# A change to a kernel

A Trainium2 kernel in raw Bass for eight cores. Each change is traced through the code before it is run; then its result is given, and at the end why.

## The inputs

From the reference program:

~~~python
kernel_name = 'mk_seq_preln_d1_jaxref_r4_9e2440'
~~~

The reference program's inputs, by name, type and shape, before any split over the cores:

~~~text
L0_attn_x: float32 [2, 1024, 512]
L0_attn_wq: float32 [512, 512]
L0_attn_wk: float32 [512, 128]
L0_attn_wv: float32 [512, 128]
L0_attn_wo: float32 [512, 512]
L0_ffn_gate_W_packed: int32 [4096, 256]
L0_ffn_gate_scales: float32 [4096, 16]
L0_ffn_up_W_packed: int32 [4096, 256]
L0_ffn_up_scales: float32 [4096, 16]
L0_ffn_down_W_packed: int32 [512, 2048]
L0_ffn_down_scales: float32 [512, 128]
~~~

## The kernel

This version passes the check below. Parts that the changes do not touch are left out, as marked.

~~~python
from contextlib import ExitStack
import concourse.bass as bass
import numpy as np
from concourse import mybir
F32 = mybir.dt.float32
F32R = mybir.dt.float32r
BF16 = mybir.dt.bfloat16
FP8 = mybir.dt.float8e5
I32 = mybir.dt.int32
U32 = mybir.dt.uint32
U8 = mybir.dt.uint8
ALU = mybir.AluOpType
ACT = mybir.ActivationFunctionType
AX_X = mybir.AxisListType.X
P = 128
CORES = 8
B, T, D = 2, 1024, 512
HEADS, KV_HEADS, HD = 16, 4, 32
REP = HEADS // KV_HEADS
KV = KV_HEADS * HD
MLP, QBLOCK = 4096, 32
DC = D // P
BANK = 512
EPS = 1e-5
MASKED = -1e30
GELU_C, GELU_A = 0.7978845608028654, 0.044715
SHARE = CORES // B
OWN = T // SHARE
OWN_TILES = OWN // P
# ... lines 30 to 44 stand in the diff
        def sem(name):
            return ctx.enter_context(nc.semaphore(name))
        def sems(prefix, names):
            return (sem(prefix + n) for n in names.split())
        def in_scope(scope):
            return lambda name, cols, dt=F32: scope.enter_context(nc.sbuf_tensor(name, [P, cols], dt))
        sb = in_scope(ctx)
        x_own = sb("x_own", OWN_TILES * D)
# ... lines 53 to 59 stand in the diff
        neg_mean = sb("neg_mean", TILES)
        var_eps = sb("var_eps", TILES)
        rstd = sb("rstd", TILES)
        minus_half = sb("minus_half", 1)
        neg_part = [sb(f"neg_part{r}", REP * OWN_TILES) for r in range(4)]
        neg_max = [sb(f"neg_max{r}", REP) for r in range(4)]
        max_parts = [sb(f"max_parts{r}", REP * 2, F32R) for r in range(4)]
        xn = [sb(f"xn{r}", D) for r in range(2)]
        lhs_hi = [sb(f"lhs_hi{r}", D, F32R) for r in range(2)]
        lhs_lo = [sb(f"lhs_lo{r}", D, F32R) for r in range(2)]
        attn = [sb(f"attn{r}", D) for r in range(OWN_TILES)]
# ... lines 71 to 73 left out
        signs = sb("signs", 3 * PADDED, U32)
        high_bits = sb("high_bits", 3 * PADDED, U32)
        values = [sb(f"values{r}", 2 * WORDS // 4, U32) for r in range(VALUES)]
# ... lines 77 to 86 stand in the diff
            q_stack = [q_stacks[u // 2][:, u % 2 * REP * P:(u % 2 + 1) * REP * P]
                       for u in range(OWN_TILES * KV_HEADS)]
            with ExitStack() as scope_a:
                sb = in_scope(scope_a)
                x_keys = sb("x_keys", KEY_TILES * D)
# ... lines 92 to 94 left out
                rope = sb("rope", TILES * ROPE_W)
# ... lines 96 to 99 left out
            with ExitStack() as scope_b:
                sb = in_scope(scope_b)
                wo_hi, wo_lo = sb("wo_hi", DC * D, F32R), sb("wo_lo", DC * D, F32R)
                with ExitStack() as scope_wo:
                    wo_raw = in_scope(scope_wo)("wo_raw", DC * D)
# ... lines 105 to 118 stand in the diff
        psum = ctx.enter_context(nc.psum_tensor("psum", [P, 8 * BANK], F32))
        def bank(n, cols=BANK, at=0):
            return psum[:, n * BANK + at:n * BANK + at + cols]
        own_dma, rope_dma, mask_dma, wo_dma = sems("", "own_dma rope_dma mask_dma wo_dma")
        w_dma = [sem("w_kv_dma"), sem("w_q_dma")]
        keys_dma = [sem(f"keys_dma{n}") for n in range(KEY_TILES)]
        codes_dma = [sem(f"codes_dma{r}") for r in range(2)]
        gu_s_dma = [sem(f"gu_s_dma{r}") for r in range(2)]
# ... lines 127 to 143 stand in the diff
        d_gate, d_up, d_square, d_inner, d_tanh, d_gelu, d_y, d_y_hi, d_y_lo, d_down, d_sum, d_out = sems(
            "d_", "gate up square inner tanh gelu y y_hi y_lo down sum out")
        def wait(eng, semaphore, value):
            if value > 0:
                eng.wait_ge(semaphore, value)
        def f32(ap):
            return ap.bitcast(F32)
        def heads_of(ap, n):
            return ap.rearrange("p (h d) -> p h d", h=n)
# ... lines 153 to 155 left out
        tiles = [(False, n) for n in range(BEFORE_OWN)] + [(True, n) for n in range(OWN_TILES)] + [
            (False, n) for n in range(BEFORE_OWN, KEY_TILES)]
        def tile_at(i):
            return tiles[i] if 0 <= i < TILES else (None, None)
        def rows_of(own, n):
            return (x_own if own else x_keys)[:, n * D:(n + 1) * D]
        def rope_of(own, n):
            return (n if own else OWN_TILES + n) * ROPE_W
        def w_piece(buf, own):
            return buf[:, 0:DC * D] if own else buf[:, DC * D:DC * (D + 2 * KV)]
        def w_chunk(buf, own, c):
# ... lines 167 to 173 stand in the diff
        UNITS = OWN_TILES * KV_HEADS
        A_XN, A_XT, A_HI, A_LO, A_PROJ, A_ROPE, A_ROT, A_V = 0, 1, 1, 1, 2, 3, 3, 3
# ... lines 176 to 186 left out
        for u in range(UNITS):
            qt = unit(u)[0]
            parts, used = [], 0
            for kb in range(KEY_TILES // OWN_TILES * (qt + 1)):
                skip = max(0, STEP * (kb - KEY_TILES // OWN_TILES * qt))
                cols = REP * (P - skip)
                if used + cols > BANK:
                    chunks.append((u, tuple(parts)))
                    parts, used = [], 0
                parts.append((kb, skip, used))
                used += cols
            chunks.append((u, tuple(parts)))
        CHUNKS = len(chunks)
        FIRST = [min(j for j, (v, _) in enumerate(chunks) if v == u) for u in range(UNITS)]
        LAST = [max(j for j, (v, _) in enumerate(chunks) if v == u) for u in range(UNITS)]
        def chunk_cols(j):
# ... lines 203 to 209 stand in the diff
            piece_slot.insert(0, int(np.floor(at)))
            at -= 1 / RATES[unit(u)[0]]
        LEAD_B = -piece_slot[0]
        maxima_at = {FIRST[u] - LEAD_MAXIMA: u for u in range(UNITS)}
        C_AT, C_PROJ, C_X, C_XN, C_XT, C_LAST = 1, 3, 4, 5, 6, 7
        c_base = [LAST[(t + 1) * KV_HEADS - 1] + LAG_SCALED for t in range(OWN_TILES)]
        C_PARTS = [(0, 0, KV_HEADS, c_base[0]), (1, 0, 2, FIRST[UNITS - 1] - 1), (1, 2, 3, LAST[UNITS - 2] + LAG_SCALED),
                   (1, 3, 4, c_base[1])]
        def c_parts(j, lag):
            return [n for n, (_, _, _, at) in enumerate(C_PARTS) if at + lag == j]
# ... lines 220 to 234 left out
        items = []
        for j in SLOTS_B:
            items += [(j, "piece", n, (b_part_max, n + 1)) for n in pieces_at(j)]
            if j in maxima_at:
                items.append((j, "maxima", maxima_at[j], (b_mt_sb, maxima_at[j] + 1)))
            if j - LAG_OUT_PS in LAST:
# ... lines 241 to 247 stand in the diff
        free_banks = [(0, (a_xt_lo, TILES)), (1, (a_xt_lo, TILES)), (2, (a_rope, TILES - 1))]
        place_of, joined = {}, False
        for j, kind, n, free in items:
            if not joined and j + START_B >= SLOTS_A.stop:
                free_banks.insert(0, (7, (a_kt_sb, KEY_TILES)))
                joined = True
            place_of[kind, n] = free_banks.pop(0)
            if (kind, n) != ("c_proj", OWN_TILES - 1):
                free_banks.append((place_of[kind, n][0], free))
        def item_bank(kind, n):
# ... lines 258 to 271 stand in the diff
        def value_columns(q, m):
            return values[q % VALUES][:, m * 2 * P:(m + 1) * 2 * P].bitcast(FP8)
        def scale_columns(src, m):
            return src[:, m * 2 * P:(m + 1) * 2 * P].unsqueeze(1).broadcast_to([P, 4, 2 * P])
# ... lines 276 to 279 left out
        def weight_slot(q, m):
            return w32[weight_order(q, m) % W_RING]
# ... lines 282 to 287 left out
        GATE, UP, UNPACKED, GU_SCALES, DN_SCALES = (0, 1), 2, 3, 4, 5
        block = ctx.enter_context(nc.Block())
        @block.sync
        def _(sp):
# ... lines 292 to 301 left out
            sp.dma_start(mask_q[:], mask_q_in.bitcast(BF16)).then_inc(mask_dma, 16)
            sp.dma_start(mask_k[:], mask_k_in.bitcast(BF16)).then_inc(mask_dma, 16)
            for n in range(BEFORE_OWN, KEY_TILES):
                load_keys(n)
            sp.dma_start(dn_s[:], dn_scales_in).then_inc(dn_s_dma, 16)
# ... lines 307 to 316 stand in the diff
                    sp.wait_ge(a_k_parts, KEY_TILES)
                    sp.wait_ge(a_rope, TILES)
                    sp.dma_start(wo_raw[:].rearrange("p (c n) -> p c n", c=DC),
                                 wo_in.rearrange("(c p) n -> p c n", p=P)).then_inc(wo_dma, 16)
            for t in range(OWN_TILES):
                sp.wait_ge(d_out, t + 1)
                sp.dma_start(out[t * P:(t + 1) * P, :], rows_of(True, t)).then_inc(out_dma, 16)
            sp.wait_ge(out_dma, 16 * OWN_TILES)
        @block.gpsimd
        def _(pool):
            pool.memset(minus_half[:], -0.5).then_inc(pool_consts, 1)
            pool.memset(ident[:], 0.0).then_inc(pool_consts, 1)
            pool.memset(ident_bf[:], 0.0).then_inc(pool_consts, 1)
            for r in range(2):
                pool.memset(f32(k_parts[r][:].rearrange("p (g c) -> p g c", g=KV_HEADS)[:, :, 0:HD]), 0.0
# ... lines 332 to 340 stand in the diff
                            ).then_inc(pool_consts, 1)
            for m in (ident[:], ident_bf[:]):
                pool.affine_select(out=m, in_=m, compare_op=ALU.not_equal, fill=1.0, base=0,
# ... lines 344 to 351 stand in the diff
                                   ALU.add).then_inc(veps_sem, 1)
                pool.wait_ge(veps_sem, n + 1)
                pool.tensor_tensor(rstd[:, n:n + 1], var_eps[:, n:n + 1], minus_half[:],
                                   ALU.pow).then_inc(rstd_sem, 1)
            def phase_a(j):
                if j < TILES:
                    pool.wait_ge(a_mean, j + 1)
                    pool.tensor_scalar(neg_mean[:, j:j + 1], mean_var[:, 2 * j:2 * j + 1], -1.0, None,
                                       ALU.mult).then_inc(a_neg_mean, 1)
# ... lines 361 to 369 left out
                if own is not None:
                    r, heads = i % 2, HEADS if own else KV_HEADS
                    dst = q_nat[n] if own else k_nat[n % 2]
# ... lines 373 to 390 left out
            def maximum_parts(n):
                u, _, c = pieces[n]
                maximum = maxima_of(u)[:, :, 0]
                if c > 0:
                    maximum = neg_max[u % 4][:]
                    pool.wait_ge(b_max, u - KV_HEADS + 1)
                else:
                    pool.wait_ge(b_part_max, n + 1)
                wait(pool, b_mt_ps, u - 3)
# ... lines 400 to 402 left out
                pool.tensor_tensor(both[:, :, 1], maximum, f32(both[:, :, 0]), ALU.subtract).then_inc(b_max_parts, 1)
            def phase_b(j):
                if 0 <= (c := j - WO_AT - 1) < DC:
# ... lines 406 to 416 stand in the diff
                if (t := c_tile(j, C_X)) is not None:
                    inverse_deviation(t, c_mean, c_veps, c_rstd)
# ... lines 419 to 425 left out
            pool.wait_ge(c_xt_lo, OWN_TILES)
            for i in range(GROUPS):
# ... lines 428 to 434 left out
                pool.tensor_tensor(act_lo[i % 2][:], y_buf[i % 2][:], f32(act_hi[i % 2][:]),
                                   ALU.subtract).then_inc(d_y_lo, 1)
        @block.scalar
        def _(act):
# ... lines 439 to 441 left out
            def w_high(own, c):
                act.wait_ge(w_dma[own], 16 if own else 32)
                act.activation(w_chunk(w_hi, own, c), w_chunk(w_raw, own, c), ACT.Copy).then_inc(w_hi_done[own], 1)
            def phase_a(j):
                i = j - A_V
                own, n = tile_at(i)
                if own is False:
# ... lines 449 to 455 stand in the diff
                    act.activation(k_stack[:].rearrange("p (g t) -> p g t", g=KV_HEADS)[:, :, n * P:(n + 1) * P],
                                   bank(6 + n % 2).rearrange("p (g t) -> p g t", g=KV_HEADS),
                                   ACT.Copy).then_inc(a_kt_sb, 1)
                own, n = tile_at(j - A_K_HI)
                if own is False:
                    act.wait_ge(a_rotated, j - A_K_HI + 1)
                    wait(act, a_kt_ps, n - 1)
                    slots = k_parts[n % 2][:].rearrange("p (g s d) -> p g s d", g=KV_HEADS, s=4)
                    act.activation(slots[:, :, 1:3, :], heads_of(k_nat[n % 2][:], KV_HEADS).unsqueeze(2)
                                   .broadcast_to([P, KV_HEADS, 2, HD]), ACT.Copy).then_inc(a_k_hi, 1)
# ... lines 466 to 495 left out
            def scales(q):
                act.wait_ge(gu_s_dma[q % 2], 16 * (q // 2 + 1))
                wait(act, w_full, weight_order(q - 1, 1) + 1)
                act.activation(bank(GU_SCALES), gu_s[q % 2][:], ACT.Copy, scale=CODE_SCALE).then_inc(s_scale, 1)
            def weight_high(q, m):
                act.wait_ge(w_full, weight_order(q, m) + 1)
                wait_part_free(act, q, m)
                act.activation(high_part(q, m), weight_slot(q, m)[:], ACT.Copy).then_inc(w_hi_part, 1)
            def phase_b(j):
                if 0 <= (c := j - WO_AT) < DC:
                    act.wait_ge(wo_dma, 16)
                    act.activation(wo_chunk(wo_hi, c), wo_chunk(wo_raw, c), ACT.Copy).then_inc(wo_hi_done, 1)
                if j - 1 in maxima_at:
                    u = maxima_at[j - 1]
# ... lines 510 to 542 stand in the diff
                if j in SLOTS_A:
                    phase_a(j)
# ... lines 545 to 550 stand in the diff
                if i > 0:
                    weight_high(i, 2)
# ... lines 553 to 555 left out
                wait(act, d_y_lo, i - 1)
# ... lines 557 to 560 left out
                act.activation(y[:], y[:], ACT.Tanh, scale=GELU_C * GELU_A).then_inc(d_tanh, 1)
# ... lines 562 to 569 left out
        def _(dve):
# ... lines 571 to 575 left out
            def phase_a(j):
# ... lines 577 to 585 left out
                if own is not None:
                    r, heads = i % 2, HEADS if own else KV_HEADS
                    if i == 0:
                        dve.wait_ge(rope_dma, 16)
# ... lines 590 to 598 stand in the diff
                        last = dve.scalar_tensor_tensor(
                            heads_of(dst[:, 0:heads * HD], heads), heads_of(bank(2 + r, heads * HD), heads),
                            rstd[:, i:i + 1], rope[:, at:at + HD].unsqueeze(1).broadcast_to([P, heads, HD]),
                            ALU.mult, ALU.mult)
                    last.then_inc(a_rope, 1)
                i = j - A_LO
                if 0 <= i < TILES:
                    r = i % 2
                    dve.wait_ge(a_xt_hi, i + 1)
                    dve.tensor_tensor(lhs_lo[r][:], bank(r), f32(lhs_hi[r][:]), ALU.subtract).then_inc(a_xt_lo, 1)
# ... lines 609 to 616 left out
            def row_maximum(n):
                u, h, c = pieces[n]
                if h == 0 and c == 0:
                    wait(dve, b_max_parts, u - 3)
                dve.wait_ge(b_by_query, n + 1)
                dve.tensor_reduce(maxima_of(u)[:, h:h + 1, c], bank(item_bank("piece", n)).unsqueeze(1), axis=AX_X,
                                  op=ALU.max, negate=True).then_inc(b_part_max, 1)
            def unpacking(q):
                src = packed[q % 2][:].rearrange("p (m c) -> p m c", m=3)
# ... lines 626 to 640 stand in the diff
            def unpack_low(q):
                _, low, _, b3, s3, _ = unpacking(q)
                if q >= VALUES:
                    dve.wait_ge(w_full, weight_order(q - VALUES, 2) + 1)
# ... lines 645 to 661 left out
            def full_weights(q, m):
                k = weight_order(q, m)
                dve.wait_ge(s_values, q + 1)
# ... lines 665 to 682 stand in the diff
                for n in pieces_at(j - 1):
                    row_maximum(n)
                for n in pieces_at(j - 1):
                    u, _, c = pieces[n]
# ... lines 687 to 722 stand in the diff
                    dst, hi = (b[:].rearrange("p (c t) -> p c t", c=DC)[:, :, t * P:(t + 1) * P]
                               for b in (xt_lo, xt_hi))
                    dve.tensor_tensor(dst, bank(item_bank("c_xt", t)).rearrange("p (c t) -> p c t", c=DC), f32(hi),
                                      ALU.subtract).then_inc(c_xt_lo, 1)
# ... lines 727 to 735 left out
            for i in range(GROUPS):
# ... lines 737 to 746 left out
                dve.scalar_tensor_tensor(y[:], y[:], 1.0 / GELU_A, gate, ALU.add, ALU.mult).then_inc(d_inner, 1)
# ... lines 748 to 752 left out
                dve.scalar_tensor_tensor(y[:], y[:], 1.0, gate, ALU.add, ALU.mult).then_inc(d_gelu, 1)
                if i + 3 < GROUPS:
                    unpack_high(i + 3)
                dve.wait_ge(d_gelu, i + 1)
                dve.wait_ge(d_up, i + 1)
# ... lines 758 to 770 stand in the diff
                    if lhs_low_done and k == 2 * len(chunks):
                        pe.wait_ge(*lhs_low_done)
                    mm = pe.matmul(dst, lhs(a, c), rhs(b, c), start=k == 0 and c == 0,
                                   stop=k == len(passes) - 1 and c == DC - 1)
                return mm
            def phase_a(j):
                own, n = tile_at(j - A_KT)
                if own is False:
                    pe.wait_ge(a_k_parts, n + 1)
                    wait(pe, a_kt_sb, n - 1)
                    for g in range(KV_HEADS):
                        mm = pe.matmul(bank(6 + n % 2, P, g * P), k_parts[n % 2][:, g * P:(g + 1) * P], ident_r[:],
# ... lines 783 to 785 left out
                if 0 <= i < TILES:
# ... lines 787 to 789 left out
                    for c in range(DC):
                        tr = pe.transpose(bank(r, P, c * P), xn[r][:, c * P:(c + 1) * P], ident[:])
# ... lines 792 to 794 left out
                if own is not None:
                    r, cols = i % 2, D if own else 2 * KV
# ... lines 797 to 811 left out
            def scores_by_query(n):
# ... lines 813 to 819 left out
                mm = pe.matmul(dst, q_stack[u][:, h * P:(h + 1) * P],
                               k_stack[:, g * T + c * BANK:g * T + (c + 1) * BANK], start=True, stop=not diagonal)
                if diagonal:
                    mm = pe.matmul(dst, ident_bf[:], mask_q[:], start=False, stop=True)
                mm.then_inc(b_by_query, 1)
            def scores_by_key(j):
                u, parts = chunks[j]
                qt, g = unit(u)
# ... lines 828 to 830 left out
                for kb, skip, before in parts:
                    n = REP * (P - skip)
                    dst = bank(3 + j % 2, n, before)
                    diagonal = kb >= KEY_TILES // OWN_TILES * qt
                    mm = pe.matmul(dst.rearrange("p (h q) -> p h q", h=REP),
# ... lines 836 to 838 left out
                    if diagonal:
                        mm = pe.matmul(dst.rearrange("p (h q) -> p h q", h=REP)[:, :, 0:STEP], ident_bf[:],
                                       mask_k[:].rearrange("p (h q) -> p h q", h=REP), start=False, stop=True)
                mm.then_inc(b_by_key, 1)
# ... lines 843 to 860 stand in the diff
                    pe.wait_ge(mask_dma, 32)
                if j == 0:
                    pe.wait_ge(a_rope, TILES)
                    for half in b_qt_sb:
                        pe.wait_ge(half, PAIRS)
                    pe.wait_ge(a_kt_sb, KEY_TILES)
# ... lines 867 to 870 left out
                if j in maxima_at:
# ... lines 872 to 874 left out
                    for h in range(REP):
                        mm = pe.matmul(bank(item_bank("maxima", u), P, h * P)[0:2, :],
                                       max_parts[u % 4][:, 2 * h:2 * h + 2], ident_r[:], start=True, stop=True)
                    mm.then_inc(b_mt_ps, 1)
                if 0 <= j - LAG_PV < CHUNKS:
                    values_product(j - LAG_PV)
                if j - LAG_OUT_PS in LAST:
# ... lines 882 to 891 stand in the diff
                    wait_item_bank(pe, "c_at", n)
                    for c in groups:
                        tr = pe.transpose(bank(item_bank("c_at", n), P, c * P), attn[t][:, c * P:(c + 1) * P],
                                          ident[:])
                    tr.then_inc(c_at_ps, 1)
                for n in c_parts(j, C_PROJ):
                    t, groups, _, _ = c_groups(n)
                    pe.wait_ge(wo_lo_done, DC)
                    pe.wait_ge(c_at_hi, n + 1)
                    if groups[0] == 0:
                        wait_item_bank(pe, "c_proj", t)
                    mm = split_product(bank(item_bank("c_proj", t)),
# ... lines 904 to 906 left out
                    if groups[-1] == KV_HEADS - 1:
                        mm.then_inc(c_proj, 1)
                        if t == OWN_TILES - 1:
                            keep_warm(WARM_NORM)
                if (t := c_tile(j, C_XT)) is not None:
                    pe.wait_ge(c_xn, t + 1)
                    wait_item_bank(pe, "c_xt", t)
                    for c in range(DC):
                        tr = pe.transpose(bank(item_bank("c_xt", t), P, c * P), xn[t][:, c::DC], ident[:])
# ... lines 916 to 922 stand in the diff
                if j >= FIRST_B:
                    phase_b(j - START_B)
            pe.wait_ge(c_xt_lo, OWN_TILES)
            def gate_up(i):
                for m, done in ((0, d_gate), (1, d_up)):
                    pe.wait_ge(w_lo_part, weight_order(i, m) + 1)
                    if m == 0:
                        wait(pe, d_gelu, i - 1)
                    else:
                        wait(pe, d_y, i)
                    for e in range(2):
                        mm = split_product(
# ... lines 935 to 940 left out
            def down(i):
                pe.wait_ge(w_lo_part, weight_order(i, 2) + 1)
                pe.wait_ge(d_y_lo, i + 1)
                for t in range(OWN_TILES):
                    for e in range(2):
                        for k, (a, b) in enumerate(((0, 0), (0, 1), (1, 0))):
                            mm = pe.matmul(
# ... lines 948 to 972 left out
    codes, scales = [], []
# ... lines 974 to 987 left out
    for core in range(CORES):
# ... lines 989 to 991 left out
        mask_q = np.where(np.arange(BANK)[None, :] > own[:, None], np.float32(MASKED), np.float32(0))
# ... lines 993 to 995 left out
            "mask_q": bfloat16_bits(mask_q), "mask_k": bfloat16_bits(np.tile(mask_k, (1, REP)))})
# ... lines 997 to 1007 left out
    for core in range(CORES):
        result[core // SHARE, core % SHARE::SHARE] = r.results[core]["out"]
    return result
~~~

## The check

Each version is built for the chip and then run in the instruction-level simulator with its race detector on. The run must end, and the outputs must be finite and agree with the reference within bounds. A version can fail by a data race, a semaphore race, a deadlock, NaN or inf, wrong values, a read of memory that it has not written, or a refusal by the build. The simulator fills memory that was never written with NaN and refuses most reads of bytes that still belong to an earlier tile. The race detector takes semaphore waits and drains, with what follows from them, as order. Queue order serves between TensorE's matmuls and transposes, except in the row-tile case below; on another engine it does not order a compute instruction's write after an earlier compute instruction's read, whatever the distance. It also counts as data races, when nothing orders them, two engines on one PSUM bank and 32-partition quadrant, reads included; two matmuls from different row tiles of one tiling mode into one bank and quadrant; and two Pool instructions in which different Q7 cores both read or both write the same 16 partitions, the cores being counted from each operand's start partition. A wait on an engine's compute instruction covers its earlier compute instructions. Most reads of SBUF or PSUM bytes last written under another tensor's name are refused, padding included.

## Change 1, to the kernel above

~~~diff
--- before.py
+++ after.py
@@ -30,15 +30,14 @@
 KEY_TILES = T // P
 TILES = OWN_TILES + KEY_TILES
 STEP = P // SHARE
-VW = 2 * HD + 2
-JOINED = HD + 2
+VW, HALF_P = HD + 2, P // 2
 ROPE_W = 2 * HD
 GROUPS = QBLOCK // 2
 WORDS = 3 * D
 QUARTER = P // (D // QBLOCK)
 CODE_SCALE = float(2 ** 14)
 PADDED = P + 2
-W_RING, W_EARLY, W_AHEAD, VALUES, SBUF_SCALED = 3, 2, 2, 3, 1
+W_RING, W_EARLY, W_AHEAD, VALUES = 3, 2, 2, 3
 def block_kernel(nc, x_own_in, x_keys_in, wq_in, wk_in, wv_in, wo_in, rope_in, mask_q_in, mask_k_in, codes_in,
                  gu_scales_in, dn_scales_in, out):
     with ExitStack() as ctx:
@@ -53,7 +52,6 @@
         ident = sb("ident", P)
         ident_r = sb("ident_r", P, F32R)
         ident_bf = sb("ident_bf", P, BF16)
-        join = sb("join", JOINED)
         mask_q, mask_k = sb("mask_q", BANK, BF16), sb("mask_k", REP * STEP, BF16)
         stats = sb("stats", 2 * 6)
         mean_var = sb("mean_var", TILES * 2)
@@ -77,10 +75,12 @@
         gu_s = [sb(f"gu_s{r}", D) for r in range(2)]
         dn_s = sb("dn_s", D)
         w32 = [sb(f"w32_{r}", 2 * D) for r in range(W_RING)]
+        dn_hi = [sb(f"dn_hi{r}", 2 * D, F32R) for r in range(2)]
+        dn_lo = [sb(f"dn_lo{r}", 2 * D, F32R) for r in range(2)]
         with ExitStack() as scope_ab:
             sb = in_scope(scope_ab)
             q_nat = [sb(f"q_nat{r}", D) for r in range(OWN_TILES)]
-            v_parts = sb("v_parts", KV_HEADS * KEY_TILES * VW, F32R)
+            v_parts = sb("v_parts", KV_HEADS * KEY_TILES * HALF_P)
             k_stack = sb("k_stack", KV_HEADS * T, F32R)
             q_parts = [sb(f"q_parts{r}", 2 * REP * 4 * HD, F32R) for r in range(2)]
             q_stacks = [sb(f"q_stacks{n}", 2 * REP * P, F32R) for n in range(OWN_TILES * KV_HEADS // 2)]
@@ -105,14 +105,10 @@
                 gu_hi = [sb(f"gu_hi{r}", 4 * D, F32R) for r in range(2)]
                 gu_lo = [sb(f"gu_lo{r}", 4 * D, F32R) for r in range(2)]
                 probs = [sb(f"probs{r}", BANK) for r in range(4)]
-                probs_hi = [sb(f"probs_hi{r}", BANK, F32R) for r in range(4)]
-                probs_lo = [sb(f"probs_lo{r}", BANK, F32R) for r in range(4)]
-                out_t = [sb(f"out_t{r}", BANK) for r in range(2)]
+                out_t = [sb(f"out_t{r}", 2 * P) for r in range(2)]
                 inv_sum = sb("inv_sum", REP)
                 xt_hi, xt_lo = sb("xt_hi", DC * OWN, F32R), sb("xt_lo", DC * OWN, F32R)
         sb = in_scope(ctx)
-        dn_hi = [sb(f"dn_hi{r}", 2 * D, F32R) for r in range(2)]
-        dn_lo = [sb(f"dn_lo{r}", 2 * D, F32R) for r in range(2)]
         y_buf = [sb(f"y_buf{r}", 2 * OWN) for r in range(2)]
         act_hi = [sb(f"act_hi{r}", 2 * OWN, F32R) for r in range(2)]
         act_lo = [sb(f"act_lo{r}", 2 * OWN, F32R) for r in range(2)]
@@ -127,17 +123,17 @@
         dn_s_dma, out_dma = sems("", "dn_s_dma out_dma")
         w_hi_done, w_lo_done = ([sem(f"w_{part}_{n}_done") for n in ("kv", "q")] for part in ("hi", "lo"))
         pool_consts, wo_hi_done, wo_lo_done = sems("", "pool_consts wo_hi_done wo_lo_done")
-        a_stats, a_mean, a_neg_mean, a_veps, a_rstd, a_xn, a_xt_ps, a_xt_hi, a_xt_lo, a_proj, a_v_hi, a_rope, \
+        a_stats, a_mean, a_neg_mean, a_veps, a_rstd, a_xn, a_xt_ps, a_xt_hi, a_xt_lo, a_proj, a_v, a_rope, \
             a_rotated, a_k_hi, a_k_parts, a_kt_ps, a_kt_sb = sems(
-                "a_", "stats mean neg_mean veps rstd xn xt_ps xt_hi xt_lo proj v_hi rope "
+                "a_", "stats mean neg_mean veps rstd xn xt_ps xt_hi xt_lo proj v rope "
                       "rotated k_hi k_parts kt_ps kt_sb")
         b_q_hi, b_q_parts, b_qt_ps, b_by_query, b_part_max, b_max, b_max_hi, b_max_parts, b_mt_ps, b_mt_sb, \
-            b_by_key, b_exp, b_hi, b_lo, b_pv, b_out_sb, b_out_ps, b_inv, b_scaled = sems(
-                "b_", "q_hi q_parts qt_ps by_query part_max max max_hi max_parts mt_ps mt_sb by_key exp hi lo pv "
-                      "out_sb out_ps inv scaled")
+            b_by_key, b_exp, b_pv, b_out_sb, b_out_ps, b_inv, b_scaled = sems(
+                "b_", "q_hi q_parts qt_ps by_query part_max max max_hi max_parts mt_ps mt_sb by_key exp pv out_sb "
+                      "out_ps inv scaled")
         b_qt_sb = [sem(f"b_qt_sb{r}") for r in range(2)]
-        c_at_ps, c_at_hi, c_at_lo, c_proj, c_x, c_stats, c_mean, c_veps, c_rstd, c_xn, c_xt_ps, c_xt_hi, c_xt_lo = sems(
-            "c_", "at_ps at_hi at_lo proj x stats mean veps rstd xn xt_ps xt_hi xt_lo")
+        c_at_ps, c_at_hi, c_at_lo, c_proj, c_x, c_kept, c_stats, c_mean, c_veps, c_rstd, c_xn, c_xt_ps, c_xt_hi, c_xt_lo = sems(
+            "c_", "at_ps at_hi at_lo proj x kept stats mean veps rstd xn xt_ps xt_hi xt_lo")
         s_packed, s_low_bits, s_low, s_high_bits, s_values, s_scale, s_dn_scale = sems(
             "s_", "packed low_bits low high_bits values scale dn_scale")
         w_full, w_hi_part, w_lo_part = sems("w_", "full hi_part lo_part")
@@ -167,7 +163,7 @@
             cols = D if own else 2 * KV
             return w_piece(buf, own)[:, c * cols:(c + 1) * cols]
         def v_part(t, at, cols):
-            return v_parts[:].rearrange("p (g t c) -> p g t c", g=KV_HEADS, c=VW)[:, :, t, at:at + cols]
+            return v_parts[:].rearrange("p (g t c) -> p g t c", g=KV_HEADS, c=HALF_P)[:, :, t, at:at + cols]
         def queries_of(pair):
             qt, g = unit(2 * pair)
             return heads_of(q_nat[qt][:, g * P:(g + 2) * P], 2 * REP)
@@ -203,7 +199,7 @@
             kb, skip, before = chunks[j][1][-1]
             return before + REP * (P - skip)
         pieces = [(u, h, c) for u in range(UNITS) for h in range(REP) for c in range(unit(u)[0] + 1)]
-        LEAD_MAXIMA, LAG_PV, LAG_OUT_SB, LAG_OUT_PS, LAG_SCALED = 2, 3, 4, 5, 6
+        LEAD_MAXIMA, LAG_PV, LAG_OUT_SB, LAG_OUT_PS, LAG_SCALED = 2, 2, 3, 4, 5
         RATES = (3, 1.143)
         piece_slot, at = [], FIRST[-1] - LEAD_MAXIMA - 2 + 1e-6
         for u, _, _ in reversed(pieces):
@@ -241,7 +237,7 @@
                 u = LAST.index(j - LAG_OUT_PS)
                 items.append((j, "out", u, (b_scaled, u + 1)))
             items += [(j, "c_at", n, (c_at_lo, n + 1)) for n in c_parts(j, C_AT)]
-            items += [(j, "c_proj", C_PARTS[n][0], (c_x, C_PARTS[n][0] + 1)) for n in c_parts(j, C_PROJ)
+            items += [(j, "c_proj", C_PARTS[n][0], (c_kept, C_PARTS[n][0] + 1)) for n in c_parts(j, C_PROJ)
                       if C_PARTS[n][1] == 0]
             if (t := c_tile(j, C_XT)) is not None:
                 items.append((j, "c_xt", t, (c_xt_lo, t + 1)))
@@ -258,14 +254,12 @@
             return place_of[kind, n][0]
         def wait_item_bank(eng, kind, n):
             eng.wait_ge(*place_of[kind, n][1])
-        PACK_AT = {-4: 0, -3: 1, c_base[-1] + C_AT: 2, c_base[-1] + C_PROJ: 3}
-        UNPACK_AT = {6: 0, CHUNKS + 1: 1, c_base[-1] + C_LAST: 2}
-        SCALES_AT = CHUNKS + 1
-        W_FULL_AT = {16: (0, 0), 22: (0, 1), CHUNKS + 2: (1, 0), c_base[-1] + C_AT + 1: (1, 1),
-                     c_base[-1] + C_XN: (0, 2)}
+        PACK_AT = {-4: 0, -3: 1, 20: 2, c_base[-1] + C_PROJ: 3}
+        UNPACK_AT = {5: 0, 14: 1, 25: 2}
+        W_FULL_AT = {12: (0, 0), 17: (0, 1), 22: (1, 0), 27: (1, 1), 32: (0, 2)}
         W_HI_PART_AT = {s + 1: v for s, v in W_FULL_AT.items()}
         W_LO_PART_AT = {s + 2: v for s, v in W_FULL_AT.items()}
-        WARM_START, WARM_NORM, WARM_SPLIT = 8, 30, 12
+        WARM_START, WARM_NORM, WARM_SPLIT = 8, 14, 6
         WO_AT = 6
         def wo_chunk(buf, c):
             return buf[:, c * D:(c + 1) * D]
@@ -307,10 +301,10 @@
             for q in range(GROUPS):
                 wait(sp, s_packed, q - 1)
                 sp.dma_start(codes[q % 2][:], codes_in[q]).then_inc(codes_dma[q % 2], 16)
-                if 0 <= q - 2 < SBUF_SCALED:
+                if 0 <= q - 2 < W_EARLY:
                     sp.wait_ge(w_full, weight_order(q - 2, 1) + 1)
                 else:
-                    wait(sp, s_scale, q - 2 - SBUF_SCALED + 1)
+                    wait(sp, s_scale, q - 2 - W_EARLY + 1)
                 sp.dma_start(gu_s[q % 2][:], gu_scales_in[q]).then_inc(gu_s_dma[q % 2], 16)
                 if q == 1:
                     sp.wait_ge(a_kt_sb, KEY_TILES)
@@ -332,9 +326,9 @@
                             ).then_inc(pool_consts, 1)
                 pool.memset(f32(q_parts[r][:].rearrange("p (h c) -> p h c", h=2 * REP)[:, :, 0:HD]), 0.0
                             ).then_inc(pool_consts, 1)
-            ones = v_parts[:].rearrange("p (b c) -> p b c", c=VW)
-            pool.memset(f32(ones[:, :, 2 * HD:2 * HD + 1]), 1.0).then_inc(pool_consts, 1)
-            pool.memset(f32(ones[:, :, 2 * HD + 1:VW]), 0.0).then_inc(pool_consts, 1)
+            ones = v_parts[:].rearrange("p (b c) -> p b c", c=HALF_P)
+            pool.memset(ones[:, :, HD:HD + 1], 1.0).then_inc(pool_consts, 1)
+            pool.memset(ones[:, :, HD + 1:HALF_P], 0.0).then_inc(pool_consts, 1)
             pool.wait_ge(pool_consts, 9)
             for r in range(2):
                 pool.memset(f32(k_parts[r][:].rearrange("p (g c) -> p g c", g=KV_HEADS)[:, :, 0:2]), 1.0
@@ -344,8 +338,6 @@
                                    pattern=[[-1, P]], channel_multiplier=1).then_inc(pool_consts, 1)
             pool.wait_ge(pool_consts, 13)
             pool.tensor_copy(ident_r[:], ident[:]).then_inc(pool_consts, 1)
-            pool.tensor_tensor(join[:, 0:HD], ident[:, 0:HD], ident[:, HD:2 * HD], ALU.add).then_inc(pool_consts, 1)
-            pool.tensor_copy(join[:, HD:JOINED], ident[:, 2 * HD:VW]).then_inc(pool_consts, 1)
             def inverse_deviation(n, mean_sem, veps_sem, rstd_sem):
                 pool.wait_ge(mean_sem, n + 1)
                 pool.tensor_scalar(var_eps[:, n:n + 1], mean_var[:, 2 * n + 1:2 * n + 2], EPS, None,
@@ -406,11 +398,6 @@
                     pool.wait_ge(wo_hi_done, c + 1)
                     pool.tensor_tensor(wo_chunk(wo_lo, c), wo_chunk(wo_raw, c), f32(wo_chunk(wo_hi, c)),
                                        ALU.subtract).then_inc(wo_lo_done, 1)
-                if 0 <= j - 2 < CHUNKS:
-                    n, r = chunk_cols(j - 2), (j - 2) % 4
-                    pool.wait_ge(b_hi, j - 1)
-                    pool.tensor_tensor(probs_lo[r][:, 0:n], probs[r][:, 0:n], f32(probs_hi[r][:, 0:n]),
-                                       ALU.subtract).then_inc(b_lo, 1)
                 for n in pieces_at(j - 1):
                     if last_piece(n):
                         maximum_parts(n)
@@ -449,7 +436,7 @@
                     act.wait_ge(a_rstd, i + 1)
                     act.wait_ge(a_proj, i + 1)
                     act.activation(v_part(n, 0, HD), heads_of(bank(2 + i % 2, KV, KV), KV_HEADS),
-                                   ACT.Copy, scale=rstd[:, i:i + 1]).then_inc(a_v_hi, 1)
+                                   ACT.Copy, scale=rstd[:, i:i + 1]).then_inc(a_v, 1)
                 own, n = tile_at(j - A_KT_SB)
                 if own is False:
                     act.wait_ge(a_kt_ps, n + 1)
@@ -510,33 +497,30 @@
                     act.wait_ge(b_mt_ps, u + 1)
                     act.activation(q_stack[u][0:2, :], bank(item_bank("maxima", u))[0:2, :],
                                    ACT.Copy).then_inc(b_mt_sb, 1)
-                if 0 <= j - 1 < CHUNKS:
-                    n, r = chunk_cols(j - 1), (j - 1) % 4
-                    act.wait_ge(b_exp, j)
-                    wait(act, b_pv, j - 4)
-                    act.activation(probs_hi[r][:, 0:n], probs[r][:, 0:n], ACT.Copy).then_inc(b_hi, 1)
                 if 0 <= j < CHUNKS:
                     n = chunk_cols(j)
                     act.wait_ge(b_by_key, j + 1)
-                    wait(act, b_lo, j - 3)
+                    wait(act, b_pv, j - 3)
                     act.activation(probs[j % 4][:, 0:n], bank(3 + j % 2, n), ACT.Exp).then_inc(b_exp, 1)
+                if j - LAG_OUT_SB in LAST:
+                    u = LAST.index(j - LAG_OUT_SB)
+                    act.wait_ge(b_pv, LAST[u] + 1)
+                    wait(act, b_out_ps, u - 1)
+                    act.activation(out_t[u % 2][:], bank(5 + u % 2, 2 * P), ACT.Copy).then_inc(b_out_sb, 1)
                 for n in c_parts(j, C_AT):
                     t, _, at, cols = c_groups(n)
                     act.wait_ge(c_at_ps, n + 1)
                     act.activation(lhs_hi[t][:, at:at + cols], bank(item_bank("c_at", n), cols, at),
                                    ACT.Copy).then_inc(c_at_hi, 1)
                 if (t := c_tile(j, C_XT)) is not None:
+                    act.wait_ge(c_xn, t + 1)
+                    act.activation(rows_of(True, t), bank(item_bank("c_proj", t)), ACT.Copy).then_inc(c_kept, 1)
                     act.wait_ge(c_xt_ps, t + 1)
                     act.activation(xt_hi[:].rearrange("p (c t) -> p c t", c=DC)[:, :, t * P:(t + 1) * P],
                                    bank(item_bank("c_xt", t)).rearrange("p (c t) -> p c t", c=DC),
                                    ACT.Copy).then_inc(c_xt_hi, 1)
                 if j in PACK_AT:
                     pack(PACK_AT[j])
-                if j == SCALES_AT:
-                    scales(1)
-                    act.wait_ge(dn_s_dma, 16)
-                    act.wait_ge(b_out_sb, UNITS - 1)
-                    act.activation(bank(DN_SCALES), dn_s[:], ACT.Copy, scale=CODE_SCALE).then_inc(s_dn_scale, 1)
                 if j in W_HI_PART_AT:
                     weight_high(*W_HI_PART_AT[j])
             for j in SLOTS:
@@ -545,6 +529,8 @@
                 if j >= FIRST_B:
                     phase_b(j - START_B)
             act.wait_ge(c_xt_lo, OWN_TILES)
+            act.wait_ge(dn_s_dma, 16)
+            act.activation(bank(DN_SCALES), dn_s[:], ACT.Copy, scale=CODE_SCALE).then_inc(s_dn_scale, 1)
             scales(W_AHEAD)
             for i in range(GROUPS):
                 y = y_buf[i % 2]
@@ -590,9 +576,7 @@
                     dve.wait_ge(a_rstd, i + 1)
                     dve.wait_ge(a_proj, i + 1)
                     if not own:
-                        dve.wait_ge(a_v_hi, n + 1)
-                        dve.scalar_tensor_tensor(v_part(n, HD, HD), heads_of(bank(2 + r, KV, KV), KV_HEADS),
-                                                 rstd[:, i:i + 1], f32(v_part(n, 0, HD)), ALU.mult, ALU.subtract)
+                        dve.wait_ge(a_v, n + 1)
                     wait(dve, a_rotated, i - 1)
                     for which, dst in enumerate((by_cos[r], by_sin[r])):
                         at = rope_of(own, n) + which * HD
@@ -626,15 +610,13 @@
                 low, high = (values[q % VALUES][:].rearrange("p (m n c) -> p m n c", m=3, n=2)[:, :, n]
                              for n in range(2))
                 b3, s3, h3 = (t[:].rearrange("p (m c) -> p m c", m=3)[:, :, 0:P] for t in (bits, signs, high_bits))
-                if q >= SBUF_SCALED:
+                if q > W_EARLY:
                     s3 = h3 = bank(UNPACKED, WORDS // 4).bitcast(U32).rearrange("p (m c) -> p m c", m=3)
                 return src, low, high, b3, s3, h3
             def unpack_low_bits(q):
                 src, _, _, b3, s3, _ = unpacking(q)
                 dve.wait_ge(s_packed, q + 1)
                 wait(dve, s_values, q)
-                if q == SBUF_SCALED:
-                    dve.wait_ge(b_exp, CHUNKS)
                 dve.tensor_scalar(s3, src, 4, 0x80808080, ALU.logical_shift_left, ALU.bitwise_and)
                 dve.tensor_scalar(b3, src, 1, 0x0E0E0E0E, ALU.logical_shift_left,
                                   ALU.bitwise_and).then_inc(s_low_bits, 1)
@@ -665,18 +647,24 @@
                 wait(dve, w_lo_part, k - W_RING + 1)
                 values4 = value_columns(q, m).rearrange("p (n c) -> p n c", n=4)
                 dst = weight_slot(q, m)[:].rearrange("p (n c) -> p n c", n=4)
-                if m == 2:
+                if (q, m) == (0, 2):
+                    dve.wait_ge(dn_s_dma, 16)
+                    dve.scalar_tensor_tensor(
+                        weight_slot(q, m)[:].rearrange("p (n c) -> p n c", n=2),
+                        value_columns(q, m).rearrange("p (n c) -> p n c", n=2), CODE_SCALE,
+                        dn_s[:].unsqueeze(1).broadcast_to([P, 2, D]), ALU.mult, ALU.mult).then_inc(w_full, 1)
+                elif m == 2:
                     dve.wait_ge(s_dn_scale, 1)
                     dve.tensor_tensor(
                         weight_slot(q, m)[:].rearrange("p (n c) -> p n c", n=2),
                         value_columns(q, m).rearrange("p (n c) -> p n c", n=2),
                         bank(DN_SCALES).unsqueeze(1).broadcast_to([P, 2, D]), ALU.mult).then_inc(w_full, 1)
-                elif q < SBUF_SCALED:
+                elif q < W_EARLY:
                     dve.wait_ge(gu_s_dma[q % 2], 16)
                     dve.scalar_tensor_tensor(dst, values4, CODE_SCALE, scale_columns(gu_s[q % 2], m), ALU.mult,
                                              ALU.mult).then_inc(w_full, 1)
                 else:
-                    dve.wait_ge(s_scale, q - SBUF_SCALED + 1)
+                    dve.wait_ge(s_scale, q - W_EARLY + 1)
                     dve.tensor_tensor(dst, values4, scale_columns(bank(GU_SCALES), m),
                                       ALU.mult).then_inc(w_full, 1)
             def phase_b(j):
@@ -687,36 +675,32 @@
                     if last_piece(n) and c > 0:
                         dve.wait_ge(b_part_max, n + 1)
                         dve.tensor_reduce(neg_max[u % 4][:], maxima_of(u), axis=AX_X, op=ALU.min).then_inc(b_max, 1)
-                if j - LAG_OUT_SB in LAST:
-                    u = LAST.index(j - LAG_OUT_SB)
-                    dve.wait_ge(b_pv, LAST[u] + 1)
-                    wait(dve, b_out_ps, u - 1)
-                    dve.tensor_copy(out_t[u % 2][0:VW, :], bank(5 + u % 2)[0:VW, :]).then_inc(b_out_sb, 1)
                 if j - LAG_SCALED in LAST:
                     u = LAST.index(j - LAG_SCALED)
                     qt, g = unit(u)
-                    sums = bank(item_bank("out", u), REP * JOINED).rearrange("p (h c) -> p h c", h=REP)
-                    inv = inv_sum[:].unsqueeze(2).broadcast_to([P, REP, HD])
-                    dst = heads_of(attn[qt][:, g * P:(g + 1) * P], REP)
+                    sums = bank(item_bank("out", u), 2 * P).rearrange("p (b a c) -> p a b c", b=2, a=2)
+                    inv = inv_sum[:].rearrange("p (a b) -> p a b", a=2)
+                    dst = attn[qt][:, g * P:(g + 1) * P].rearrange("p (a b d) -> p a b d", a=2, b=2)
                     dve.wait_ge(b_out_ps, u + 1)
                     wait(dve, b_scaled, u)
-                    dve.reciprocal(inv_sum[:], sums[:, :, HD]).then_inc(b_inv, 1)
+                    dve.reciprocal(inv, sums[:, :, :, HD]).then_inc(b_inv, 1)
                     dve.wait_ge(b_inv, u + 1)
-                    dve.tensor_tensor(dst, sums[:, :, 0:HD], inv, ALU.mult).then_inc(b_scaled, 1)
+                    dve.tensor_tensor(dst, sums[:, :, :, 0:HD], inv.unsqueeze(3).broadcast_to([P, 2, 2, HD]),
+                                      ALU.mult).then_inc(b_scaled, 1)
                 for n in c_parts(j, C_AT):
                     t, _, at, cols = c_groups(n)
                     dve.wait_ge(c_at_hi, n + 1)
                     dve.tensor_tensor(lhs_lo[t][:, at:at + cols], bank(item_bank("c_at", n), cols, at),
                                       f32(lhs_hi[t][:, at:at + cols]), ALU.subtract).then_inc(c_at_lo, 1)
                 if (t := c_tile(j, C_X)) is not None:
-                    x = rows_of(True, t)
+                    x = bank(item_bank("c_proj", t))
                     dve.wait_ge(c_proj, t + 1)
-                    dve.tensor_tensor(x, x, bank(item_bank("c_proj", t)), ALU.add).then_inc(c_x, 1)
+                    dve.tensor_tensor(x, rows_of(True, t), x, ALU.add).then_inc(c_x, 1)
                     dve.wait_ge(c_x, t + 1)
                     moments(x, t, c_stats, c_mean)
                 if (t := c_tile(j, C_XN)) is not None:
                     dve.wait_ge(c_rstd, t + 1)
-                    dve.tensor_scalar(xn[t][:], rows_of(True, t), mean_var[:, 2 * t:2 * t + 1], rstd[:, t:t + 1],
+                    dve.tensor_scalar(xn[t][:], bank(item_bank("c_proj", t)), mean_var[:, 2 * t:2 * t + 1], rstd[:, t:t + 1],
                                       ALU.subtract, ALU.mult).then_inc(c_xn, 1)
                 if (t := c_tile(j, C_LAST)) is not None:
                     dve.wait_ge(c_xt_hi, t + 1)
@@ -758,13 +742,14 @@
                 dve.scalar_tensor_tensor(y[:], y[:], 0.5, up, ALU.mult, ALU.mult).then_inc(d_y, 1)
             for t in range(OWN_TILES):
                 dve.wait_ge(d_sum, t + 1)
+                dve.wait_ge(c_kept, t + 1)
                 dve.tensor_tensor(rows_of(True, t), rows_of(True, t), bank(6 + t), ALU.add).then_inc(d_out, 1)
         @block.tensor
         def _(pe):
-            pe.wait_ge(pool_consts, 16)
+            pe.wait_ge(pool_consts, 14)
             def keep_warm(n):
                 for _ in range(n):
-                    pe.matmul(bank(6, P), ident_r[:], ident_r[:], start=True, stop=True)
+                    pe.matmul(bank(6), ident_bf[:], mask_q[:], start=True, stop=True)
             def split_product(dst, lhs, rhs, lhs_low_done=None, chunks=range(DC)):
                 passes = [(0, b, c) for c in chunks for b in range(2)] + [(1, 0, c) for c in chunks]
                 for k, (a, b, c) in enumerate(passes):
@@ -843,18 +828,18 @@
             def values_product(j):
                 u, parts = chunks[j]
                 g = unit(u)[1]
-                acc = bank(5 + u % 2)[0:VW, :].rearrange("p (h q) -> p h q", h=REP)
+                acc = bank(5 + u % 2, 2 * P).rearrange("p (h q) -> p h q", h=2)
                 if j == FIRST[u]:
                     wait(pe, b_out_sb, u - 1)
-                pe.wait_ge(b_lo, j + 1)
+                pe.wait_ge(b_exp, j + 1)
                 for kb, skip, before in parts:
                     n = REP * (P - skip)
-                    at = (g * KEY_TILES + kb) * VW
-                    for k, part in enumerate((probs_hi, probs_lo)):
-                        mm = pe.matmul(acc[:, :, skip:], v_parts[:, at:at + VW],
-                                       part[j % 4][:, before:before + n].rearrange("p (h q) -> p h q", h=REP),
-                                       start=kb == 0 and k == 0,
-                                       stop=j == LAST[u] and (kb, skip, before) == parts[-1] and k == 1)
+                    at = (g * KEY_TILES + kb) * HALF_P
+                    heads = probs[j % 4][:, before:before + n].rearrange("p (h q) -> p h q", h=REP)
+                    for half in range(2):
+                        mm = pe.matmul(acc[half * HALF_P:(half + 1) * HALF_P, :, skip:], v_parts[:, at:at + HALF_P],
+                                       heads[:, 2 * half:2 * half + 2, :], start=kb == 0,
+                                       stop=j == LAST[u] and (kb, skip, before) == parts[-1])
                 mm.then_inc(b_pv, 1)
             def phase_b(j):
                 if j == -LEAD_B:
@@ -882,10 +867,10 @@
                     u = LAST.index(j - LAG_OUT_PS)
                     pe.wait_ge(b_out_sb, u + 1)
                     wait_item_bank(pe, "out", u)
-                    for h in range(REP):
-                        mm = pe.matmul(bank(item_bank("out", u), JOINED, h * JOINED),
-                                       out_t[u % 2][0:VW, h * P:(h + 1) * P], join[0:VW, :], start=True, stop=True)
-                    mm.then_inc(b_out_ps, 1)
+                    for b in range(2):
+                        tr = pe.transpose(bank(item_bank("out", u), P, b * P), out_t[u % 2][:, b * P:(b + 1) * P],
+                                          ident[:])
+                    tr.then_inc(b_out_ps, 1)
                 for n in c_parts(j, C_AT):
                     t, groups, _, _ = c_groups(n)
                     pe.wait_ge(b_scaled, t * KV_HEADS + groups[-1] + 1)
@@ -916,7 +901,6 @@
                     tr.then_inc(c_xt_ps, 1)
                     if t == OWN_TILES - 1:
                         keep_warm(WARM_SPLIT)
-            keep_warm(WARM_START)
             for j in SLOTS:
                 if j in SLOTS_A:
                     phase_a(j)
~~~

### Trace

1. Hunks in order.
 - Constants: `VW = HD + 2`, `HALF_P = 64`; `JOINED` and `SBUF_SCALED` go.
 - `join` goes; `dn_hi`/`dn_lo` move ahead of `scope_ab`.
 - `v_parts` becomes F32 with 64-column blocks.
 - `probs_hi`/`probs_lo` go; `out_t` shrinks to 256 columns.
 - Semaphores: `a_v_hi` becomes `a_v`; `b_hi`, `b_lo` go; `c_kept` appears.
 - Lags become 2, 3, 4, 5; the `c_proj` bank is freed by `c_kept`.
 - Pack, unpack and weight tables move earlier; scale early-window becomes `W_EARLY`.
 - Pool: ones/zeros memsets, no `join`, no low parts.
 - ACT: no `probs_hi`; it now fills `out_t` and copies the residual back; `DN_SCALES` is written after the slots.
 - DVE: no V residual, the residual stays in PSUM, (0,2) scales from `dn_s`.
 - PE: two 64-row value products, two transposes, wait 14, other warm-up operands.

2. Pool counts. Three memsets, four in the `r` loop, two on `ones` give 9, matching `wait_ge(pool_consts, 9)`. Two memsets give 11, two selects 13, `ident_r` 14. `pe.wait_ge(pool_consts, 14)` matches. Columns 0..31 of each V block come from ACT, 32 is one, 33..63 zero: every byte of 64 is written.

3. Chunk geometry. For `qt` 0 the widths 512, 384, 256, 128 make 3 chunks; for `qt` 1 there are 7. `CHUNKS` = 40, `FIRST` = 0,3,6,9,12,19,26,33, `LAST` = 2,5,8,11,18,25,32,39. So `c_base` = 16 and 44.

4. Is the value product legal and rightly laid out? `acc[half * HALF_P:...]` has 64 rows at partition 0 or 64, both fp32 operands, moving shape [128, 2, 128-skip]. Each half clears only its own two quadrants at `kb == 0`, where skip is 0. The Trainium skill's PSUM page makes the zero region one bank times the written quadrants, so half 1 does not clear half 0. The two are column tiles of one row tile, on one queue. Row `half*64+c`, column `b*128+q` is head `2*half+b`. After transposing, column is `b*128+half*64+c`; `"p (b a c) -> p a b c"` with a = half gives head 2a+b, which is the order of `dst`. `sums[:, :, :, HD]` is the ones row. All 128×256 of `out_t` is written.

5. Probability ring. Exp j overwrites the slot of chunk j-4 and waits `b_pv` at j-3, i.e. chunk j-4 finished. j = 0: no wait; j = 22: 19; j = 39: 36. PE issues product j-4 at slot j-2, so no cycle. The product waits `b_exp` j+1, and that ACT instruction also covers the earlier V writes.

6. Output copy. ACT at `LAST[u]+3` waits `b_pv` (PE slot `LAST[u]+2`) and `b_out_ps` u-1; PE transposes at +4, DVE divides at +5. Bank 5+u%2 is restarted only after `b_out_sb` u-1. For u = 7: slots 41, 42, 43, 44. `dve.wait_ge(a_v, n + 1)` still keeps DVE off ACT's bank.

7. Does the removed `b_lo` wait leave an access unordered? `wo_raw` is 8 KiB, closed before `gu_hi`, so `gu_hi[0]` takes its bytes. Pool reads `wo_raw` chunks 0..3 at slots 7..10, and ACT formerly learned of this through `b_lo`. Now ACT writes (0,0) at slot 13. Piece slots fall from 29 by 0.8749: the last piece of u = 4 is at 8, so Pool's maximum for it is at slot 9, after chunk 2. ACT's slot 11 waits `b_mt_ps` 5; the PE wait on Pool's maximum for it is left out, but the matmul reads `max_parts`. That covers chunks 0..2. For (0,1) at slot 18, u = 5's maximum (Pool slot 16) is awaited at ACT slot 18 first and covers chunk 3. If `high_part` takes halves by m, as the 4·D width suggests, both writes are ordered; that helper is left out.

8. Weights. Order 0..4 remains (0,0),(0,1),(1,0),(1,1),(0,2). Ring waits at k = 3 and 4 need `w_lo_part` 1 and 2, set at slots 14 and 19, before 27 and 32. `gu_s` for q = 2 waits `w_full` 2, for q = 3 waits 4, for q = 4 `s_scale` 1, which `scales(2)` gives. `full_weights(2, ·)` asks `s_scale` 1. (0,2) reads `dn_s` after its DMA. `codes` 2 needs `s_packed` 1 (slot -4), so `pack(2)` at 20 can proceed. PSUM unpacking starts at q = 3, in the group loop, after bank 3's last score was consumed.

9. Scales. Bank 5 is written after `c_xt_lo` 2, which lies behind PE's wait for `b_out_sb` 8. Bank 4 likewise.

10. Residual. DVE adds into the `c_proj` bank (one PSUM input), waits `c_x`, takes moments, writes `xn`; ACT waits `c_xn`, copies to `x_own`, increments `c_kept`; DVE's final add waits `c_kept`. PE reaches banks 0, 1, 2 again after `c_xt_lo`, behind `c_xt_hi`, behind the copy. No same-bank overlap.

11. Does the later release stall PE for ever? `c_proj` 0 takes its bank at slot 19. Four banks rotate. Next items: pieces at 20.25, 21.13, 22.0009, 22.876: the fourth, at slot 22, takes this bank and waits `c_kept` 1. ACT makes it at slot 16+6 = 22, after `exp` 22, which waits `b_by_key` 23. DVE's `c_xn` is at slot 21 and needs nothing from PE slot 22. If PE issues `scores_by_key(22)` before that slot's pieces, ACT proceeds and the wait ends. In the reverse order PE and ACT block each other. The lines with that order (867 to 870) are left out. They directly follow the `j == 0` waits on `a_rope` and `a_kt_sb`, which guard banks 3 and 4 of the by-key scores; that placing suits by-key first, without proving it.

12. Space and scopes. The outer scope gains 16 KiB; `scope_b` loses about 18 KiB. `y_buf`, `act_hi`, `act_lo` now lie over `q_nat` and `v_parts`, finished long before `c_xt_lo`. The total cannot be formed.

13. Warm-ups write bank 6 with `mask_q`, after `mask_dma` 32 and after ACT's last read of bank 6 at slot 42, which PE awaited. The values are finite and later overwritten.

14. Weighing. No printed line gives a fault. The riskiest new access is the slot-22 piece on the bank released by `c_kept`; ACT's copy, needing only `exp` 22 and `c_xn` 1, closes it if by-key scores go first. A deadlock there is the chief alternative, then the `wo_raw` bytes. The forecast is a pass.

Verdict before the run: it passes the check (chance of passing: 68 in 100).

### Result

The version passed the check. It also gave the right result on a Trainium2 chip.

## Why change 1 passed

A near version failed with a data race:

~~~text
PsumBankConflict: PSUM bank conflict (core 0): PE WRITE(psum) and the earlier PE WRITE(psum) both use PSUM bank 1, partitions 0-31, and nothing orders them: the earlier instruction is PE instruction #309 and engine PE is only synchronized with PE instructions through #298. PSUM collision: two Tensor Engine matmuls from different row tiles (stationary operands at SBUF partitions 0 and 64, tiling mode 64x128) write the same PSUM bank quadrant (partitions 0-127 and 0-127) without ordering. The PE array runs different row tiles of one tiling mode concurrently; on trn2 this is NRT error 1004 (PSUM_COLLISION) at 4 or more fp32 columns per matmul and silently wrong sums at 1-2 columns.
[cut]
~~~

From that version to this one (the hunks that bear on the fault; 2 others are left out):

~~~diff
--- before.py
+++ after.py
@@ -679,12 +679,13 @@
                     u = LAST.index(j - LAG_SCALED)
                     qt, g = unit(u)
-                    sums = bank(item_bank("out", u), REP * VW).rearrange("p (h c) -> p h c", h=REP)
-                    inv = inv_sum[:].unsqueeze(2).broadcast_to([P, REP, HD])
-                    dst = heads_of(attn[qt][:, g * P:(g + 1) * P], REP)
+                    sums = bank(item_bank("out", u), 2 * P).rearrange("p (b a c) -> p a b c", b=2, a=2)
+                    inv = inv_sum[:].rearrange("p (a b) -> p a b", a=2)
+                    dst = attn[qt][:, g * P:(g + 1) * P].rearrange("p (a b d) -> p a b d", a=2, b=2)
                     dve.wait_ge(b_out_ps, u + 1)
                     wait(dve, b_scaled, u)
-                    dve.reciprocal(inv_sum[:], sums[:, :, HD]).then_inc(b_inv, 1)
+                    dve.reciprocal(inv, sums[:, :, :, HD]).then_inc(b_inv, 1)
                     dve.wait_ge(b_inv, u + 1)
-                    dve.tensor_tensor(dst, sums[:, :, 0:HD], inv, ALU.mult).then_inc(b_scaled, 1)
+                    dve.tensor_tensor(dst, sums[:, :, :, 0:HD], inv.unsqueeze(3).broadcast_to([P, 2, 2, HD]),
+                                      ALU.mult).then_inc(b_scaled, 1)
                 for n in c_parts(j, C_AT):
                     t, _, at, cols = c_groups(n)
@@ -867,9 +868,7 @@
                     pe.wait_ge(b_out_sb, u + 1)
                     wait_item_bank(pe, "out", u)
-                    for h in range(REP):
-                        at = h // 2 * HALF_P
-                        tr = pe.transpose(bank(item_bank("out", u), VW, h * VW),
-                                          out_t[u % 2][at:at + VW, h % 2 * P:(h % 2 + 1) * P],
-                                          ident[at:at + VW, at:at + VW])
+                    for b in range(2):
+                        tr = pe.transpose(bank(item_bank("out", u), P, b * P), out_t[u % 2][:, b * P:(b + 1) * P],
+                                          ident[:])
                     tr.then_inc(b_out_ps, 1)
                 for n in c_parts(j, C_AT):
~~~

The delicate place is the return of `out_t` to query order. Heads 2 and 3 now sit at partitions 64 up, while one PSUM bank receives all four heads. `pe.transpose(bank(item_bank("out", u), P, b * P), out_t[u % 2][:, b * P:(b + 1) * P], ident[:])` keeps it right: both transposes use all 128 rows, so there is one row tile, and queue order between TensorE instructions serves.

The near version transposed `out_t[u % 2][at:at + VW, ...]` with `at = h // 2 * HALF_P`. Rows start at 0 for heads 0 and 1 and at 64 for heads 2 and 3, and 34 rows fit a 64-row tile. The message says exactly that: stationary operands at partitions 0 and 64, mode 64x128, both writing bank 1. The pair is a transpose of head 0 or 1 and one of head 2 or 3: the diff shows no other operand that starts at partition 64. The message and the PSUM page agree on the rule: two matmuls from different row tiles of one tiling mode may not write one bank and quadrant unordered.

The earlier kernel read `out_t[u % 2][0:VW, ...]`, always from partition 0. The split value product is safe as well: `v_parts[:, at:at + HALF_P]` takes all 128 rows, and its halves are column tiles on disjoint partitions. The DVE's `"p (b a c) -> p a b c"` view follows the new layout.

The trace in hindsight. The forecast was right. One remark is false: step 11 says that the `j == 0` waits on `a_rope` and `a_kt_sb` guard banks 3 and 4. The printed code ties `a_rope` to banks 2 and 3 (`bank(2 + r, heads * HD)`) and `a_kt_sb` to banks 6 and 7 (`bank(6 + n % 2)`), so that hint for by-key first was weaker than stated. Step 4 came nearest: "column tiles of one row tile" clears the value product, and its head order recounts correctly. It treated the transposes only as layout, so the row-tile risk that the near version met was never asked about there. Step 6 covers only their waits. Step 11 rested on left-out lines for the order of slot 22; the pass settles that PE and ACT do not block there. Step 7 rested on the unseen `high_part` and an unseen Pool-to-PE wait; the pass shows no race on those bytes. Step 12 formed no space total; the build accepted it.

To carry over. When a change stacks heads on separate partition ranges and then transposes them into one PSUM bank, compare the start partition and row count of every stationary operand: different row tiles of one tiling mode writing one bank and quadrant need an order beyond the TensorE queue.
